# A change to a kernel

A Trainium2 kernel in raw Bass. Each change is traced through the code before it is run; then its result is given, and at the end why.

## The inputs

From the reference program:

~~~python
kernel_name = 'mk_prb_d1_jaxref_r8_c9dc63'
_drawn_inputs = setup_inputs
def setup_inputs(seed: int=0):
    np.random.seed(seed)
    _w = jnp.asarray
    def _L0_attn_setup():
        import jax, jax.numpy as jnp
        import numpy as np
        HEADS = 16
        SCALE = 8.0
        EPS = 1e-12
        def _l2norm(t):
            n = jnp.sqrt(jnp.sum(t * t, axis=-1, keepdims=True))
            return t / jnp.maximum(n, EPS)
        key = jax.random.key(seed)
        k0, k1, k2, k3, k4 = jax.random.split(key, 5)
        b, n, d = (1, 512, 128)
        w_scale = 1.0 / np.sqrt(d)
        return {'x': jax.random.normal(k0, (b, n, d), dtype=jnp.float32), 'Wq': jax.random.normal(k1, (d, d), dtype=jnp.float32) * w_scale, 'Wk': jax.random.normal(k2, (d, d), dtype=jnp.float32) * w_scale, 'Wv': jax.random.normal(k3, (d, d), dtype=jnp.float32) * w_scale, 'Wo': jax.random.normal(k4, (d, d), dtype=jnp.float32) * w_scale}
    _L0_attn_in = _L0_attn_setup()
    def _L0_ffn_setup():
        import jax, jax.numpy as jnp
        import numpy as np
        B, S, H, M, E, K = (4, 256, 128, 512, 8, 2)
        key = jax.random.key(seed)
        ks = jax.random.split(key, 6)
        x = jax.random.normal(ks[0], (B, S, H), dtype=jnp.float32)
        Wr = jax.random.normal(ks[1], (E, H), dtype=jnp.float32) * (1.0 / np.sqrt(H))
        W1 = jax.random.normal(ks[2], (E, M, H), dtype=jnp.float32) * np.sqrt(2.0 / (H + M))
        b1 = jax.random.normal(ks[3], (E, M), dtype=jnp.float32) * 1e-06
        W2 = jax.random.normal(ks[4], (E, H, M), dtype=jnp.float32) * np.sqrt(2.0 / (H + M))
        b2 = jax.random.normal(ks[5], (E, H), dtype=jnp.float32) * 1e-06
        return {'x': x, 'Wr': Wr, 'W1': W1, 'b1': b1, 'W2': W2, 'b2': b2}
    _L0_ffn_in = _L0_ffn_setup()
    _d = {'L0_attn_x': _L0_attn_in['x'], 'L0_attn_Wq': _L0_attn_in['Wq'], 'L0_attn_Wk': _L0_attn_in['Wk'], 'L0_attn_Wv': _L0_attn_in['Wv'], 'L0_attn_Wo': _L0_attn_in['Wo'], 'L0_ffn_Wr': _L0_ffn_in['Wr'], 'L0_ffn_W1': _L0_ffn_in['W1'], 'L0_ffn_b1': _L0_ffn_in['b1'], 'L0_ffn_W2': _L0_ffn_in['W2'], 'L0_ffn_b2': _L0_ffn_in['b2']}
    _x0 = _d['L0_attn_x']
    _d['L0_attn_x'] = jax.random.normal(jax.random.fold_in(jax.random.key(seed), 1), (16, 512, 128), dtype=_x0.dtype)
    del _x0
    return _d
def setup_inputs(seed=0):
    import zlib
    import numpy as np
    out = dict(_drawn_inputs(seed))
    spreads = {}
    factors = {}
    for name, (base, spread) in spreads.items():
        noise = np.random.default_rng([zlib.crc32(name.encode()), seed]).standard_normal(out[name].shape)
        drawn = base * np.exp(spread * noise) if base else spread * noise
        out[name] = jnp.asarray(drawn.astype(out[name].dtype))
    for name, factor in factors.items():
        out[name] = (out[name] * factor).astype(out[name].dtype)
    return out
~~~

## The kernel

This version passes the check below. Parts that the changes do not touch are left out, as marked.

~~~python
from contextlib import ExitStack
import concourse.bass as bass
from concourse import mybir
P = 128
ALU = mybir.AluOpType
ACT = mybir.ActivationFunctionType
AX = mybir.AxisListType
F32 = mybir.dt.float32
F16 = mybir.dt.float16
I32 = mybir.dt.int32
def build(nc, x, Wq, Wk, Wv, Wo, Wr, W1, b1, W2_, b2, out):
    NB, N, D = x.shape
    E, M, _ = W1.shape
    H, DH = 16, D // 16
    TB = N // P
    T = NB * TB
    QH, NQ = 4, H // 4
    MC = M // P
    TOPK = 2
    FJ = 2
    FT = FJ * P
    FSH = FT.bit_length() - 1
    FFN_TILES = (TOPK * NB * N + E * (FT - 1)) // FT
    SLOTS = FFN_TILES * FT
    HALF = NB // 2
    EARLY = (TOPK * HALF * N - E * (FT - 1) + FT - 1) // FT
    COVER = (TOPK * HALF * N + E * (FT - 1)) // FT
    RETURN0 = COVER + 2
    BACK0 = RETURN0 + 4
    MOVES = TB * TOPK
    MORE = MOVES + 1
    SENT = MOVES + MORE * (HALF - 1)
    LEAD = 4
    SCALE, NORM_EPS, LN_EPS = 8.0, 1e-12, 1e-5
    UP = 64.0
    NQK = 2 * H
    WV0, WEND = E + 2 * D, E + 3 * D
    B1C, W2C, B2C = M, M + MC, 2 * M + MC
    WX = B2C + D
    ST = 4 * TB
    SELECT = 11
    UN = 5
    UW = 1024
    PARTS = [(0, 0, P, P, N - P), (0, 0, 0, 0, P), (1, 1, P, P, N - P), (3, 1, 0, 3 * P, P), (2, 4, 0, 2 * P, 2 * P)]
    KEPT = [0, 2, 1, 3, 4]
    VW = 2 * DH + 2
    with ExitStack() as ctx:
        def sb(name, shape, dt=F32):
            return ctx.enter_context(nc.sbuf_tensor(name, shape, dt))
        def sem(name):
            return ctx.enter_context(nc.semaphore(name))
        def sems(names):
            return [sem(n) for n in names.split()]
        def pair(name):
            return [sem(f"{name}{s}") for s in range(2)]
        def dram(name, shape, dt=F32):
            return nc.dram_tensor(name, shape, dt).ap()
        xn_rows = dram("xn_rows", [NB, N, D])
        xn_cols = dram("xn_cols", [NB, D, N])
        slot_x = dram("slot_x", [SLOTS + E * FT, D])
        slot_y = dram("slot_y", [SLOTS, D])
        identf = sb("identf", [P, P])
        identh = sb("identh", [P, P], F16)
        before = sb("before", [P, P], F16)
        ones = sb("ones", [P, P], F16)
# ... lines 66 to 72 left out
        wexp = sb("wexp", [P, E, WX])
        b1n = sb("b1n", [E * MC, P])
        acc = sb("acc", [P, T, D])
        xs = sb("xs", [P, 2, 2, TB, D])
# ... lines 77 to 84 left out
        totals = xs[:, 0, 0].rearrange("p t d -> p (t d)").bitcast(F16)[:, 0:T * E].rearrange("p (c n) -> p c n", n=P)
        prob = sb("prob", [P, 2, UN, UW])
        flat_prob = prob[:].rearrange("p a u w -> p (a u w)")
        w1n = flat_prob[:, 0:M].rearrange("p (c d) -> p c d", c=MC)
        w2n = flat_prob[:, M:2 * M]
        sq = flat_prob[:, 2 * M:2 * M + 4 * TB * 2 * D].rearrange("p (a s t c) -> p a s t c", a=2, s=2, t=TB)
# ... lines 91 to 111 left out
        gate = sb("gate", [P, TOPK, T])
        tile_i = sb("tile_i", [P, FFN_TILES], I32)
        lastf = sb("lastf", [P, 4, E])
        last_i = sb("last_i", [P, E], I32)
# ... lines 116 to 118 left out
        dup = sb("dup", [P, TB, 2, H, 4 * DH], F16)
        qks = sb("qks", [P, 2, 2, NQ, N], F16)
        v = sb("v", [P, 2, TB * H, VW])
        rs = sb("rs", [P, N // 32, 2])
# ... lines 123 to 138 left out
        ys = flat_xs[:, 4 * FT:6 * FT].rearrange("p (s j d) -> p s j d", s=2, j=FJ)
        hs = flat_prob[:, 0:2 * MC * FT].rearrange("p (s c n) -> p s c n", s=2, c=MC)
        ws = flat_prob[:, 2 * MC * FT:2 * MC * FT + 2 * WX].rearrange("p (s w) -> p s w", s=2)
        assert 2 * MC * FT + 2 * WX <= UN * UW and D == P and NB * TB * E == 512
        psum = ctx.enter_context(nc.psum_tensor("psum", [P, 8, 512], F32))
        score = [psum[:, 2 * s:2 * s + 2, :].rearrange("p a b -> p (a b)") for s in range(2)]
# ... lines 145 to 147 left out
        ps_last = [ps_out, psum[:, 5, :]]
        ps_pick = psum[:, 5, 3 * D:3 * D + FFN_TILES]
        made, zero_made = sems("made zero_made")
        w_in, wv_in, acc_in, b1_in, b2_in, wn_in = sems("w_in wv_in acc_in b1_in b2_in wn_in")
# ... lines 152 to 164 left out
        qk_turned = [sem(f"qk_turned{t}") for t in range(TB)]
        scored, exp_done, masked, masked2 = sems("scored exp_done masked masked2")
        pv_done, o_evac, wo_in = sems("pv_done o_evac wo_in")
        rs_done, norm_done, ot_ready = sems("rs_done norm_done ot_ready")
        outp_done, added, idx_ready, combined, stored = sems("outp_done added idx_ready combined stored")
        rows_in, moved, xg_in, y_out = pair("rows_in"), pair("moved"), pair("xg_in"), pair("y_out")
        xgtr_done, xgt_ready, w1_ready, w2_ready, hid_done = sems("xgtr_done xgt_ready w1_ready w2_ready hid_done")
        gelu_done, y_done, ys_ready = sems("gelu_done y_done ys_ready")
        block = ctx.enter_context(nc.Block())
        def some(count):
            return not isinstance(count, int) or count > 0
        def counted_by(eng, count):
            return count if isinstance(count, int) else eng.to_reg(count)
        def known(i, value):
            return isinstance(i, int) and i == value
        def at(i, n=1):
            return slice(i, i + n) if isinstance(i, int) else bass.ds(i, n)
        def batch_rows(t, b):
            return t.rearrange("b (t p) d -> p (b t) d", p=P)[:, at(TB * b, TB), :]
        def batch_cols(b):
            return xn_cols.rearrange("b d n -> d b n")[:, at(b), :].rearrange("d b n -> d (b n)")
        def tile_rows(t, k):
            return t.rearrange("(u p) d -> p u d", p=P)[:, at(FJ * k, FJ), :]
        def stage_a(eng, step):
            for i in range(4):
                step(i, i % 2, i // 2)
            with eng.Fori(2, NB // 4 - 1) as j:
                step(2 * j, 0, j)
                step(2 * j + 1, 1, j)
            for i in range(NB // 2 - 2, NB // 2):
                step(i, i % 2, i // 2)
        def attention(eng, body, between, each=False):
            for b in range(HALF if each else 3):
                body(b, b % 2)
            if not each:
                with eng.Fori(1, HALF // 2 - 1) as i:
                    body(2 * i + 1, 1)
                    body(2 * i + 2, 0)
                body(HALF - 1, 1)
            between()
            body(HALF, 0, second=True)
            with eng.Fori(HALF // 2, NB // 2 - 2) as i:
                body(2 * i + 1, 1, second=True)
                body(2 * i + 2, 0, second=True)
            body(NB - 3, 1, second=True)
            body(NB - 2, 0, second=True)
            body(NB - 1, 1, second=True, last=True)
        def expert_tiles(eng, step):
            for k in range(4):
                step(k, k % 2)
            with eng.Fori(2, FFN_TILES // 2 - 1) as i:
                step(2 * i, 0)
                step(2 * i + 1, 1)
            for k in range(2 * (FFN_TILES // 2 - 1), FFN_TILES):
                step(k, k % 2)
        @block.sync
        def _(sp):
            def load_x(i, par):
                for s in range(2):
                    if some(2 * i + s - 3):
                        sp.wait_ge(xn_ready, 2 * i + s - 3)
                    sp.dma_start(xs[:, par, s], batch_rows(x, 2 * i + s)).then_inc(xs_in[par][s], 16)
            def load_weights(i):
                if some(2 * i):
                    sp.wait_ge(wtr_done, 2 * i)
                w1_e = W1.rearrange("e (c m) d -> m (e c) d", m=P)[:, at(MC * i, MC), :]
                sp.dma_start(w1n, w1_e).then_inc(wn_in, 16)
                w2_e = W2_.rearrange("e d m -> d e m")[:, at(i), :].rearrange("d e m -> d (e m)")
                sp.dma_start(w2n, w2_e).then_inc(wn_in, 16)
            def store(i, par):
                for s in range(2):
                    sp.wait_ge(xn_ready, 2 * i + s + 1)
                    sp.dma_start(batch_rows(xn_rows, 2 * i + s), xns[:, s]).then_inc(rows_out[s], 16)
                for s in range(2):
                    sp.wait_ge(xts_ready, 2 * i + s + 1)
                    sp.dma_start(batch_cols(2 * i + s), xts[:, par, s]).then_inc(cols_out[par][s], 16)
            def step(i, par, j):
                if not known(i, 0):
                    store(i - 1, 1 - par)
                load_weights(i)
                if not (known(i, NB // 2 - 2) or known(i, NB // 2 - 1)):
                    load_x(i + 2, par)
            load_x(0, 0)
            sp.dma_start(wall[:, 0:E], Wr.rearrange("e d -> d e"), allow_slow_non_contiguous=True).then_inc(w_in, 16)
            sp.dma_start(wall[:, E:E + D], Wq).then_inc(w_in, 16)
            sp.dma_start(wall[:, E + D:WV0], Wk).then_inc(w_in, 16)
# ... lines 251 to 253 left out
            def load_xt(b):
                if some(TB * b):
                    sp.wait_ge(proj_done, TB * b)
                sp.dma_start(xt[:], batch_cols(b)).then_inc(xt_in, 16)
# ... lines 258 to 274 left out
            def load_rows(m, j):
                if some(8 * MOVES * (m - j)):
                    sp.wait_ge(moved[j], 8 * MOVES * (m - j))
                sp.dma_start(rows[:, j, 0], batch_rows(xn_rows, m)).then_inc(rows_in[j], 16)
# ... lines 279 to 282 left out
            def turn_qk(b, t, par):
                tiles, units = counted_by(sp, TB * b + t + 1), counted_by(sp, UN * NQ * (b - 1))
                sp.wait_ge(made, 1)
                sp.wait_ge(dup_done, tiles)
                if some(b - 1):
                    sp.wait_ge(scored, units)
                sp.wait_ge(made, 1)
                to = qks[:, par].rearrange("p s q n -> p (s q) n")[:, :, t * P:(t + 1) * P]
                sp.dma_start_transpose(to, dup[:, t].rearrange("p s h c -> p (s h c)")).then_inc(qk_turned[t], 16)
# ... lines 292 to 299 left out
            def load_acc(first, tiles):
                acc_rows = x.rearrange("b (t p) d -> p (b t) d", p=P)
                sp.dma_start(acc[:, first:first + tiles, :], acc_rows[:, first:first + tiles, :]).then_inc(acc_in, 16)
            load_acc(0, T // 2)
            def store_out(m):
                sp.wait_ge(added, m + 1)
                sp.dma_start(batch_rows(out, m), acc[:, at(TB * m, TB), :]).then_inc(stored, 16)
            rows_at = {(1, 1): 2, (2, 1): 3, (3, 1): 4, (4, 1): 5, (5, 0): 6, (5, 3): 7, (6, 3): 8, (7, 3): 9}
            def rows_due(b, t):
                if (b, t) in rows_at:
                    load_rows(rows_at[b, t], rows_at[b, t] % 2)
            def load_tile(k, s):
                if some(k - 1):
                    sp.wait_ge(xgtr_done, k - 1)
                sp.dma_start(xg[:, s], tile_rows(slot_x, k)).then_inc(xg_in[s], 16)
            def first_tiles():
                for j in range(2):
                    sp.wait_ge(moved[j], 8 * MOVES * HALF)
                for k in range(2):
                    load_tile(k, k)
            def body(b, par, second=False, last=False):
                if not last:
                    for t in range(TB):
                        if not second:
                            rows_due(b, t)
                        if t == TB - 1 and known(b, HALF - 1):
                            first_tiles()
                        elif t == TB - 1 and not known(b, NB - 2):
                            load_xt(b + 2)
                        turn_qk(b + 1, t, 1 - par)
                if not second:
                    rows_due(b, TB)
                else:
                    if not known(b, HALF):
                        count = counted_by(sp, MOVES * (b - 1))
                        sp.wait_ge(made, 1)
                        sp.wait_ge(combined, count)
                        store_out(b - HALF - 1)
                        store_out(b - 2)
            def store_tile(k, s):
                sp.wait_ge(ys_ready, k + 1)
                sp.dma_start(tile_rows(slot_y, k), ys[:, s]).then_inc(y_out[s], 16)
            def between():
                load_tile(2, 0)
                def step(k, s):
                    if isinstance(k, int) and k + 3 == EARLY:
                        for j in range(2):
                            sp.wait_ge(moved[j], 8 * MOVES * NB)
                    if not isinstance(k, int) or k + 3 < FFN_TILES:
                        load_tile(k + 3, 1 - s)
                    if not known(k, 0):
                        store_tile(k - 1, 1 - s)
                    if known(k, 3):
                        load_xt(HALF + 1)
                    if isinstance(k, int) and k < 4:
                        load_acc(T // 2 + T // 8 * k, T // 8)
                    if isinstance(k, int) and k in (0, 3, 6, 9, 13, 16):
                        m = HALF + 2 + (0, 3, 6, 9, 13, 16).index(k)
                        load_rows(m, m % 2)
                for k in range(2 * ((EARLY - 1) // 2)):
                    step(k, k % 2)
                with sp.Fori((EARLY - 1) // 2, FFN_TILES // 2 - 1) as i:
                    step(2 * i, 0)
                    step(2 * i + 1, 1)
                for k in range(2 * (FFN_TILES // 2 - 1), FFN_TILES):
                    step(k, k % 2)
                store_tile(FFN_TILES - 1, (FFN_TILES - 1) % 2)
# ... lines 367 to 377 left out
        def _(pool):
# ... lines 379 to 433 left out
            def step(i, par, j):
                if not known(i, 0):
                    sum_squares(i - 1, 1 - par)
# ... lines 437 to 461 left out
            def exps_done(count):
                count = counted_by(pool, count)
                pool.wait_ge(made, 1)
                pool.wait_ge(exp_done, count)
            def mask_inner(n, w, u):
                exps_done(UN * n + u + 1)
                p = prob[:, w % 2, KEPT[u], :].rearrange("p (r a c) -> p r a c", r=2, c=P)[:, :, 0:2]
                pool.affine_select(out=p, in_=p, compare_op=ALU.is_ge, fill=0.0, base=0,
                                   pattern=[[0, 2], [0, 2], [1, P]], channel_multiplier=-1).then_inc(masked, 1)
            def mask_first(n, w):
                exps_done(UN * n + 3)
                p = prob[:, w % 2, 0:2, :].rearrange("p u (r c) -> p (u r) c", r=2)[:, :, 0:P]
                pool.affine_select(out=p, in_=p, compare_op=ALU.is_ge, fill=0.0, base=0,
                                   pattern=[[0, QH], [1, P]], channel_multiplier=-1).then_inc(masked, 1)
            def send(b, w, place):
                turn_of = [(w, place) for w in range(NQ) for place in ((0, 1, 2) if w == NQ - 1 else (0, 2))]
                if (w, place) in turn_of:
                    piece = MOVES + MORE * (b - 1) + turn_of.index((w, place))
                    move(piece // MOVES, piece // MOVES % 2, piece % MOVES, False)
            def body(b, par, second=False, last=False):
                if known(b, HALF):
                    for s in range(2):
                        pool.wait_ge(y_out[s], 16 * ((FFN_TILES + 1 - s) // 2))
                for w in range(NQ):
                    n = NQ * b + w
                    for half in range(2):
                        if half == 0:
                            mask_inner(n, w, 1)
                        else:
                            mask_first(n, w)
                            if not second and not known(b, 0):
                                send(b, w, 1)
                            mask_inner(n, w, 3)
                        slot = 2 * w + half
                        if known(b, 0) and slot == 3:
                            pool.wait_ge(routed, 1)
                            pool.wait_ge(padded, 16 * E)
                        if not second and not known(b, 0):
                            send(b, w, 0 if half == 0 else 2)
                            continue
                        order = [0], [1], [2], [3], [4], [5], [6], [7]
                        if known(b, 0):
                            order = [], [], [], [0, 1], [2, 3], [4, 5], [6], [7]
                        if last:
                            order = [0, 1], [2, 3], [4, 5], [6, 7], [], [], [], []
                        for o in order[slot]:
                            move(b, par, o, second)
            def at_tile(k, phase):
# ... lines 510 to 513 left out
                elif phase == 3:
                    count = counted_by(pool, MC * (k + 1))
                    pool.wait_ge(made, 1)
                    pool.wait_ge(gelu_done, count)
                else:
                    count = counted_by(pool, 2 * k + phase)
                    pool.wait_ge(made, 1)
                    pool.wait_ge(hid_done, count)
            def paced(m, j, k, back):
                if back:
                    beats = ((0, 0), (0, 2), (1, 0), (1, 1), (2, 0), (2, 1), (2, 3), (3, 1)) if j == 0 else \
                        ((0, 2), (1, 0), (1, 2), (1, 3), (2, 1), (2, 3), (3, 0), (3, 2))
                else:
                    beats = (0, 0), (0, 1), (0, 3), (1, 0), (1, 2), (1, 3), (2, 1), (2, 2)
                for o in range(MOVES):
                    tile, phase = beats[o]
                    if some(k + tile + 1):
                        at_tile(k + tile, phase)
                    move(m, j, o, back, early=back)
            def between():
                for piece in range(SENT, MOVES * NB):
                    beats = (0, 0), (0, 2), (0, 3), (1, 1), (1, 3), (2, 0), (2, 2)
                    at_beat = piece - SENT - LEAD
                    if some(at_beat + 1):
                        tile, phase = beats[at_beat % 7]
                        at_tile(3 * (at_beat // 7) + tile, phase)
                    move(piece // MOVES, piece // MOVES % 2, piece % MOVES, False)
                for s in range(2):
                    pool.wait_ge(y_out[s], 16 * ((COVER + 1 - s) // 2))
                for j in range(2):
                    paced(j, j, RETURN0 + 3 * j, True)
                with pool.Fori(1, HALF // 2) as i:
                    for j in range(2):
                        paced(2 * i + j, j, 7 * i + 3 * j + RETURN0, True)
            attention(pool, body, between, each=True)
        @block.scalar
        def _(act):
            def deviation(i):
                for s in range(2):
                    act.wait_ge(mv_ready, 2 * i + s + 1)
                    act.activation(std[:, s], mv[:, s, :, 1], ACT.Sqrt).then_inc(std_ready, 1)
            def squares(i, par, s):
                for t in range(TB):
                    tile = TB * (2 * i + s) + t
                    if t == 0 and some(2 * i + s - 3):
                        act.wait_ge(ss_ready, 2 * i + s - 3)
                    act.wait_ge(joint_done, tile + 1)
                    act.activation(sq[:, par, s, t, :], psum[:, 2 + t, E:WV0], ACT.Square)
                    act.copy(logits[:, at(tile), :], psum[:, 2 + t, 0:E].rearrange("p (a e) -> p a e", a=1))\
                        .then_inc(sq_ready, 1)
            def roots(i):
                for s in range(2):
                    act.wait_ge(ss_ready, 2 * i + s + 1)
                    act.activation(norms[:, at(TB * (2 * i + s), TB), :], sums[:, s], ACT.Sqrt, scale=1.0 / UP ** 2)\
                        .then_inc(norms_ready, 1)
            def step(i, par, j):
                for s in range(2):
                    act.wait_ge(tr_done, 2 * i + s + 1)
                    if some(16 * j):
                        act.wait_ge(cols_out[par][s], 16 * j)
                        act.wait_ge(joint_done, TB * (2 * i + s - 3))
                    act.copy(xts[:, par, s], psum[:, s, :]).then_inc(xts_ready, 1)
                if not (known(i, 0) or known(i, 1) or known(i, 2)):
                    roots(i - 3)
                if not known(i, 0):
                    squares(i - 1, 1 - par, 0)
                if not known(i, NB // 2 - 1):
                    deviation(i + 1)
                if not known(i, 0):
                    squares(i - 1, 1 - par, 1)
                for k in range(2):
                    act.wait_ge(wtr_done, 2 * i + k + 1)
                    w = wexp[:, at(i), k * W2C:k * W2C + M]
                    act.copy(w, psum[:, 6 + k, :].rearrange("p (a m) -> p a m", a=1)).then_inc(wt_ready, 1)
            deviation(0)
            stage_a(act, step)
            for s in range(2):
                squares(NB // 2 - 1, 1, s)
            for i in range(NB // 2 - 3, NB // 2):
                roots(i)
            def body(b, par, second=False, last=False):
                for q in range(NQ):
                    n = NQ * b + q
                    for u in range(UN):
                        act.wait_ge(scored, UN * n + u + 1)
                        if u == 0:
                            if some(n - 1):
                                act.wait_ge(pv_done, n - 1)
                        act.activation(prob[:, q % 2, KEPT[u], :], score[(q + u) % 2], ACT.Exp,
                                       scale=SCALE / UP ** 2).then_inc(exp_done, 1)
            def gelus(k, s):
                for c in range(MC):
                    if c % 2 == 0:
                        act.wait_ge(hid_done, 2 * k + c // 2 + 1)
                    if c == 0:
                        if some(k - 1):
                            act.wait_ge(y_done, k - 1)
                    act.activation(hs[:, s, c, :], psum[:, 2 * s + c // 2, (c % 2) * FT:(c % 2 + 1) * FT],
                                   ACT.Gelu, bias=ws[:, s, B1C + c:B1C + c + 1]).then_inc(gelu_done, 1)
            def between():
                act.wait_ge(selected, T // ST)
                act.activation(gapx[:, 0, :], gap[:], ACT.Exp).then_inc(gap_exp, 1)
                expert_tiles(act, gelus)
            attention(act, body, between)
        @block.tensor
        def _(pe):
            pe.wait_ge(made, 2)
            def joint(i, par):
                for s in range(2):
                    pe.wait_ge(xts_ready, 2 * i + s + 1)
                    for t in range(TB):
                        tile = TB * (2 * i + s) + t
                        if some(tile - TB + 1):
                            pe.wait_ge(sq_ready, tile - TB + 1)
                        pe.matmul(psum[:, 2 + t, 0:WV0], xts[:, par, s, t * P:(t + 1) * P], wall[:, 0:WV0],
                                  start=True, stop=True).then_inc(joint_done, 1)
            def step(i, par, j):
                for s in range(2):
# ... lines 632 to 642 left out
                if some(2 * i):
                    pe.wait_ge(wt_ready, 2 * i)
                for c in range(MC):
                    mm = pe.transpose(psum[:, 6, c * P:(c + 1) * P], w1n[:, c, :], identf[:])
                mm.then_inc(wtr_done, 1)
                for c in range(MC):
                    mm = pe.transpose(psum[:, 7, c * P:(c + 1) * P], w2n[:, c * P:(c + 1) * P], identf[:])
                mm.then_inc(wtr_done, 1)
            stage_a(pe, step)
            def project(b, t):
                tile = TB * b + t
                if t == 0:
                    pe.wait_ge(xt_in, 16 * (b + 1))
                if not known(b, 0):
                    if t == 1 and some(b - 2):
                        pe.wait_ge(added, b - 2)
                    pe.wait_ge(proj_evac, (tile, tile - 2, tile, tile - 2)[t])
                bank = psum[:, t, :] if known(b, 0) else ps_proj[t]
                pe.matmul(bank[:, 0:3 * D], xt[:, t * P:(t + 1) * P], wall[:, E:WEND],
                          start=True, stop=True).then_inc(proj_done, 1)
            pairs = [v[:, i].rearrange("p (m j) x -> p m (j x)", j=2) for i in range(2)]
            def scores(b, par, w, u):
                n = NQ * b + w
                if w == 0 and u == 0:
                    for t in range(TB):
                        pe.wait_ge(qk_turned[t], 16 * (b + 1))
                if some(UN * n + u - 1):
                    pe.wait_ge(exp_done, UN * n + u - 1)
                s = score[(w + u) % 2]
                q = 2 * (w // 2) + u // 2
                if u == 4:
                    parts = [(2 * (w // 2) + ch, 2, ch * 2 * P, 2 * P, 2 * P) for ch in range(2)]
                elif u % 2 == 0:
                    parts = [(q, 0, 0, 0, N)]
                else:
                    parts = [(q, 1, P, P, N - P), (q, 3, 0, 3 * P, P)]
                for q, kt, col, first, cols in parts:
                    for r in range(2):
                        g = 64 * r + 32 * (w % 2)
                        mm = pe.matmul(s[:, r * N + col:r * N + col + cols], qks[g:g + 32, par, 1, q, kt * P:(kt + 1) * P],
                                       qks[g:g + 32, par, 0, q, first:first + cols], start=True, stop=True)
                mm.then_inc(scored, 1)
            def weigh(b, par, w, parts):
                n, odd = NQ * b + w, w % 2
                for i in parts:
                    kt, slot, col, first, cols = PARTS[i]
                    if i == 0:
                        if not odd and some(2 * b + w // 2 - 1):
                            pe.wait_ge(o_evac, 2 * b + w // 2 - 1)
                        pe.wait_ge(exp_done, UN * n + 3)
                    if i == 1:
                        pe.wait_ge(masked, 3 * n + 2)
                    if i == 2:
                        pe.wait_ge(masked, 3 * n + 3)
                    if i == 4:
                        pe.wait_ge(masked2, n + 1)
                    for g in range(QH):
                        ch, r = g // 2, g % 2
                        u = slot if slot == 4 else slot + 2 * ch
                        c = r * N + col + (ch * cols if slot == 4 else 0)
                        pair = QH * (w // 2) + g
                        lhs = pairs[par][:, kt * H // 2 + pair, odd * (DH + 1):odd * (DH + 1) + VW]
                        mm = pe.matmul(ps_octet[w // 2][32 * g:32 * g + VW, first:first + cols], lhs,
                                       prob[:, w % 2, KEPT[u], c:c + cols], start=(i == 0 and not odd),
                                       stop=(i == 4 and odd == 1), skip_group_check=True)
                if parts[-1] == 4:
                    mm.then_inc(pv_done, 1)
            def out_project(b, projected):
                pe.wait_ge(ot_ready, b + 1)
                pe.wait_ge(proj_evac, projected)
                for t in range(TB):
                    mm = pe.matmul(ps_out[:, t * D:(t + 1) * D], ot[:, t * P:(t + 1) * P], wo[:],
                                   start=True, stop=True)
                mm.then_inc(outp_done, 1)
            pe.wait_ge(wv_in, 16)
            pe.wait_ge(xts_ready, NB)
            project(0, 0)
            project(0, 1)
            joint(NB // 2 - 1, 1)
            pe.wait_ge(sq_ready, T)
            project(0, 2)
            project(0, 3)
            pe.wait_ge(b1_in, 16)
            pe.wait_ge(wt_ready, 2 * (NB // 2))
            pe.transpose(psum[:, 6, 0:E * MC], b1n[:], identf[0:E * MC, 0:E * MC]).then_inc(btr_done, 1)
            pe.wait_ge(selected, T // ST)
            flat_both = both[:].rearrange("p t e -> p (t e)")
            for c in range(T * E // P):
                mm = pe.matmul(ps_o[:, c * P:(c + 1) * P], flat_both[:, c * P:(c + 1) * P], ones[:],
                               start=True, stop=True)
            mm.then_inc(counted, 1)
            pe.wait_ge(totals_read, 1)
            pe.wait_ge(later_ready, 1)
            for c in range(T * E // P):
                mm = pe.matmul(ps_o[:, E:2 * E], totals[:, c, :], residue[:], start=(c == 0), stop=(c == T * E // P - 1))
            for c in range(T * E // P // 2):
                mm = pe.matmul(ps_o[:, 0:E], totals[:, c, :], residue[:], start=(c == 0),
                               stop=(c == T * E // P // 2 - 1))
            mm.then_inc(counted, 1)
            pe.matmul(ps_pc, before[:], flat_both, start=True, stop=False)
            for c in range(T * E // P):
                mm = pe.matmul(ps_pc, totals[:, c, :], later[:, c].rearrange("p t e -> p (t e)"),
                               start=False, stop=(c == T * E // P - 1))
            mm.then_inc(placed, 1)
            pe.wait_ge(bt_ready, 1)
            pe.wait_ge(proj_evac, TB)
            def body(b, par, second=False, last=False):
                if known(b, HALF):
                    pe.wait_ge(gelu_done, MC * FFN_TILES)
                    pe.wait_ge(ys_ready, FFN_TILES)
                for w in range(NQ):
                    weighs = not (w == 0 and (known(b, 0) or known(b, HALF)))
                    before_this = (b, par, w - 1) if w else (b - 1, 1 - par, NQ - 1)
                    scores(b, par, w, 0)
                    if w == 0 and not last:
                        project(b + 1, 0)
                    elif w == 1 and not last:
                        project(b + 1, 1)
                    elif w == 2 and not last:
                        project(b + 1, 2)
                    elif w == 3 and not known(b, 0):
                        if known(b, 1):
                            pe.wait_ge(wo_in, 16 * 2 * QH)
                        out_project(b - 1, TB * (b + 1) if last else TB * (b + 2) - 1)
                    if known(b, 1) and w == 2:
                        pe.wait_ge(pick_ready, 1)
                        pe.wait_ge(proj_evac, TB * (b + 1) + 2)
                        pe.matmul(ps_pick, pick[:], identh[:, 0:FFN_TILES], start=True, stop=True).then_inc(picked, 1)
                    scores(b, par, w, 1)
                    if weighs:
                        if w == 1:
                            pe.wait_ge(proj_evac, TB * (b + 1))
                            if known(b, 0):
                                pe.wait_ge(routed, 1)
                        weigh(*before_this, [0])
                    scores(b, par, w, 2)
                    if weighs:
                        weigh(*before_this, [1, 2])
                    scores(b, par, w, 3)
                    if w == 2 and not last:
                        if known(b, 1):
                            pe.wait_ge(plan_ready, 1)
                        project(b + 1, 3)
                    elif weighs:
                        weigh(*before_this, [3, 4])
                    scores(b, par, w, 4)
                    if w == 2 and not last:
                        weigh(*before_this, [3, 4])
            def between():
                weigh(HALF - 1, 1, NQ - 1, range(5))
                pe.wait_ge(o_evac, 2 * HALF - 1)
                pe.wait_ge(proj_evac, TB * (HALF + 1))
                def turn_x(k, s):
                    pe.wait_ge(xg_in[s], 8 * (k - s) + 16)
                    if some(k - 1):
                        pe.wait_ge(xgt_ready, k - 1)
                    for j in range(FJ):
                        mm = pe.transpose(psum[:, 4 + s, j * P:(j + 1) * P], xg[:, s, j, :], identf[:])
                    mm.then_inc(xgtr_done, 1)
                def hidden(k, s):
                    pe.wait_ge(xgt_ready, k + 1)
                    pe.wait_ge(w1_ready, k + 1)
                    if some(MC * (k - 1)):
                        pe.wait_ge(gelu_done, MC * (k - 1))
                    for c in range(MC):
                        mm = pe.matmul(psum[:, 2 * s + c // 2, (c % 2) * FT:(c % 2 + 1) * FT],
                                       ws[:, s, c * P:(c + 1) * P], xgt[:, s, :], start=True, stop=True)
                        if c % 2:
                            mm.then_inc(hid_done, 1)
                def outputs(k, s):
                    if known(k, 0):
                        pe.wait_ge(added, HALF - 1)
                    if known(k, 1):
                        pe.wait_ge(o_evac, 2 * HALF)
                    pe.wait_ge(w2_ready, k + 1)
                    pe.wait_ge(gelu_done, MC * (k + 1))
                    if some(k - 1):
                        pe.wait_ge(ys_ready, k - 1)
                    for j in range(FJ):
                        for c in range(MC):
                            mm = pe.matmul(psum[:, 6 + s, j * D:(j + 1) * D], hs[:, s, c, j * P:(j + 1) * P],
                                           ws[:, s, W2C + c * D:W2C + (c + 1) * D],
                                           start=(c == 0), stop=(c == MC - 1))
                    mm.then_inc(y_done, 1)
                turn_x(0, 0)
                def step(k, s):
                    if not isinstance(k, int) or k + 1 < FFN_TILES:
                        turn_x(k + 1, 1 - s)
                    hidden(k, s)
                    if not known(k, 0):
                        outputs(k - 1, 1 - s)
                expert_tiles(pe, step)
                outputs(FFN_TILES - 1, (FFN_TILES - 1) % 2)
            attention(pe, body, between)
            weigh(NB - 1, 1, NQ - 1, range(5))
            pe.wait_ge(added, NB - 1)
            for h in range(2):
                pe.wait_ge(ot_ready, NB + h)
                for t in range(TB // 2 * h, TB // 2 * (h + 1)):
                    mm = pe.matmul(ps_last[h][:, t * D:(t + 1) * D], ot[:, t * P:(t + 1) * P], wo[:],
                                   start=True, stop=True)
                mm.then_inc(outp_done, 1)
        @block.vector
        def _(dve):
            back_t = back[:].rearrange("p (a e) -> p a e", a=1).broadcast_to([P, ST, E])
            def by_expert(ap):
                return ap.rearrange("p (t a) -> p t a", a=1).broadcast_to([P, ST, E])
            def select(h, c):
                tiles = at(ST * h, ST)
                src = spent[:] if c else logits[:, tiles, :]
                k = SELECT * h + 6 * c
                if c == 0:
                    count = counted_by(dve, ST * (h + 1))
                    dve.wait_ge(made, 1)
                    dve.wait_ge(sq_ready, count)
                    if some(h):
# ... lines 859 to 914 left out
            def step(i, par, j):
                normalise(i, par)
                if not known(i, NB // 2 - 1):
                    statistics(i + 1, 1 - par, j + par)
                if known(i, 3):
                    dve.wait_ge(made, 3)
                if par == 1 and not known(i, 1):
                    select(j - 1, 0)
                if par == 0 and not (known(i, 0) or known(i, 2)):
                    select(j - 2, 1)
# ... lines 925 to 932 left out
            def next_step():
                nonlocal steps
                steps += 1
                return steps
            def scale_of(b):
                if some(TB * b):
                    dve.wait_ge(qn_done, TB * b)
                dve.tensor_scalar(rnb[:], norms[:, at(TB * b, TB), :], NORM_EPS / UP, None, ALU.max)\
                    .then_inc(rn_done, 1)
                dve.wait_ge(rn_done, 2 * b + 1)
                dve.reciprocal(rnb[:], rnb[:]).then_inc(rn_done, 1)
            def prepare(b, par, t):
# ... lines 945 to 959 left out
                def twice(ap):
                    return ap.rearrange("p h (a d) -> p h a d", a=1).broadcast_to([P, H, 2, DH])
# ... lines 962 to 966 left out
                dve.tensor_tensor(k_to[:, :, 1, :, :], k32, k_to[:, :, 0, :, :], ALU.subtract).then_inc(dup_done, 1)
                if t == 0 and some(NQ * (b - 1)):
                    dve.wait_ge(pv_done, NQ * (b - 1))
                dve.tensor_copy(v[:, par, t * H:(t + 1) * H, 0:DH], bank[:, 2 * D:3 * D].rearrange("p (h d) -> p h d", d=DH))\
                    .then_inc(proj_evac, 1)
# ... lines 972 to 986 left out
            def stepped(ins):
                ins.then_inc(r_step, 1)
                dve.wait_ge(r_step, next_step())
# ... lines 990 to 1029 left out
                def of_half(ap):
                    return ap[:, h:h + 1, :].broadcast_to([P, T // 2, E])
# ... lines 1032 to 1045 left out
            def pick_tiles():
                stepped(dve.tensor_scalar(past[:], ends[:].rearrange("p c e -> p (c e)"), tile_at[:], None, ALU.is_le))
                stepped(dve.tensor_tensor(past[:], past[:], weight[:], ALU.mult))
                stepped(dve.tensor_reduce(expert[:], past[:], AX.X, ALU.add))
                dve.tensor_scalar(pick[:], ones[:], expert[:], None, ALU.mult).then_inc(pick_ready, 1)
            def write_plan():
                dve.wait_ge(picked, 1)
                dve.tensor_copy(tile_i[:], ps_pick).then_inc(plan_ready, 1)
            def mask2(n, q):
                dve.wait_ge(exp_done, UN * (n + 1))
                p = prob[:, q % 2, QH, :].rearrange("p (g c) -> p g c", g=QH)[:, :, 0:P]
                dve.tensor_tensor(p, p, causal[:].rearrange("p (a c) -> p a c", a=1).broadcast_to([P, QH, P]), ALU.mult)\
                    .then_inc(masked2, 1)
# ... lines 1059 to 1075 left out
            def turn_divided(b):
                dve.wait_ge(norm_done, 2 * b + 2)
                if some(b):
                    dve.wait_ge(outp_done, b)
                dve.transpose(ot, divided).then_inc(ot_ready, 1)
            def add_attention(b, combines):
                dve.wait_ge(outp_done, b + 1)
                if some(combines):
                    dve.wait_ge(combined, combines)
                if known(b, 0):
                    dve.wait_ge(acc_in, 16)
                a = acc[:, at(TB * b, TB), :]
                dve.tensor_tensor(a, ps_out.rearrange("p (t d) -> p t d", t=TB), a, ALU.add).then_inc(added, 1)
# ... lines 1089 to 1103 left out
            def body(b, par, second=False, last=False):
                for w in range(NQ):
                    n = NQ * b + w
                    if w == 0:
                        if not last:
                            scale_of(b + 1)
                        if not (known(b, 0) or known(b, HALF)):
                            mask2(n - 1, NQ - 1)
                        if not last:
                            prepare(b + 1, 1 - par, 0)
                    elif w == 1:
                        if not (known(b, 0) or known(b, HALF)):
                            divide(b - 1, 1)
                            turn_divided(b - 1)
                        mask2(n - 1, 0)
                        if not last:
                            prepare(b + 1, 1 - par, 1)
                    elif w == 2:
                        mask2(n - 1, 1)
                        if not last:
                            prepare(b + 1, 1 - par, 2)
                    else:
                        if not last:
                            prepare(b + 1, 1 - par, 3)
                        mask2(n - 1, 2)
                        divide(b, 0)
                    if second and not known(b, HALF) and w in (1, 3):
                        combine(b - 1, 1 - par, range(MOVES // 4 * (w - 1), MOVES // 4 * (w + 1)))
                    if w == 3 and not known(b, 0):
                        add_attention(b - 1, MOVES * b if second else 0)
                    if last and w == 3:
                        combine(b, par, range(2))
                    if known(b, 0) and w == 3:
                        pick_tiles()
                    if known(b, 1) and w == 1:
                        write_plan()
            def between():
                dve.wait_ge(b2_in, 16)
                dve.wait_ge(bt_ready, 1)
                dve.wait_ge(wt_ready, 2 * (NB // 2))
                dve.wait_ge(pv_done, NQ * HALF - 1)
                def copy_w1(k, s):
                    e = dve.value_load(tile_i[0:1, at(k)], min_val=0, max_val=E - 1)
                    if some(k - 1):
                        dve.wait_ge(hid_done, 2 * (k - 1))
                        dve.wait_ge(gelu_done, MC * (k - 1))
                    dve.tensor_copy(ws[:, s:s + 1, 0:W2C], wexp[:, at(e), 0:W2C]).then_inc(w1_ready, 1)
                    return e
                def copy_w2(k, s, e):
                    if some(k - 1):
                        dve.wait_ge(y_done, k - 1)
                        dve.wait_ge(ys_ready, k - 1)
                    dve.tensor_copy(ws[:, s:s + 1, W2C:WX], wexp[:, at(e), W2C:WX]).then_inc(w2_ready, 1)
                def copy_x(k, s):
                    dve.wait_ge(xgtr_done, k + 1)
                    if some(2 * (k - 1)):
                        dve.wait_ge(hid_done, 2 * (k - 1))
                    dve.tensor_copy(xgt[:, s, :], psum[:, 4 + s, 0:FT]).then_inc(xgt_ready, 1)
                def copy_y(k, s):
                    dve.wait_ge(y_done, k + 1)
                    if some(8 * (k - s)):
                        dve.wait_ge(y_out[s], 8 * (k - s))
                    bias = ws[:, s:s + 1, B2C:WX].broadcast_to([P, FJ, D])
                    dve.tensor_tensor(ys[:, s], psum[:, 6 + s, 0:FT].rearrange("p (j d) -> p j d", j=FJ), bias, ALU.add)\
                        .then_inc(ys_ready, 1)
                def share_gates():
                    dve.wait_ge(gap_exp, 1)
                    dve.tensor_scalar(gapx[:, 1], gapx[:, 0], 1.0, None, ALU.add).then_inc(r_step, 1)
                    dve.wait_ge(r_step, next_step())
                    dve.reciprocal(gate[:, 0], gapx[:, 1]).then_inc(r_step, 1)
                    dve.wait_ge(r_step, next_step())
                    dve.tensor_tensor(gate[:, 1], gate[:, 0], gapx[:, 0], ALU.mult).then_inc(r_step, 1)
                    dve.wait_ge(r_step, next_step())
# ... lines 1177 to 1180 left out
                def step(k, s):
                    more = not isinstance(k, int) or k + 1 < FFN_TILES
                    if more:
                        e = copy_w1(k + 1, 1 - s)
                        copy_x(k + 1, 1 - s)
                    if not known(k, 0):
                        copy_y(k - 1, 1 - s)
                    if more:
                        copy_w2(k + 1, 1 - s, e)
# ... lines 1190 to 1234 left out
            def add_half(h):
                dve.wait_ge(outp_done, NB + h)
                if h == 0:
                    dve.wait_ge(combined, MOVES * NB)
                first = TB * (NB - 1) + TB // 2 * h
                a = acc[:, first:first + TB // 2, :]
                whole = ps_last[h].rearrange("p (t d) -> p t d", t=TB)
                dve.tensor_tensor(a, whole[:, TB // 2 * h:TB // 2 * (h + 1), :], a, ALU.add).then_inc(added, 1)
# ... lines 1243 to 1247 left out
_INS = ["L0_attn_x", "L0_attn_Wq", "L0_attn_Wk", "L0_attn_Wv", "L0_attn_Wo", "L0_ffn_Wr", "L0_ffn_W1", "L0_ffn_b1",
        "L0_ffn_W2", "L0_ffn_b2"]
def kernel(**inputs):
# ... lines 1251 to 1255 left out
    for name in _INS:
        a = _np.ascontiguousarray(inputs[name])
        arrays[f"in_{name}"] = a
        args.append(nc.dram_tensor(f"in_{name}", a.shape, mybir.dt.from_np(a.dtype), kind="ExternalInput").ap())
    shape = arrays["in_L0_attn_x"].shape
    args.append(nc.dram_tensor("out_0", shape, F32, kind="ExternalOutput").ap())
# ... lines 1262 to 1265 left out
~~~

## The check

Each version is built for the chip and then run in the instruction-level simulator with its race detector on. The run must end, and the outputs must be finite and agree with the reference within bounds. A version can fail by a data race, a semaphore race, a deadlock, NaN or inf, wrong values, a read of memory that it has not written, or a refusal by the build. The simulator fills memory that was never written with NaN and refuses most reads of bytes that still belong to an earlier tile.

## Change 1, to the kernel above

~~~diff
--- before.py
+++ after.py
@@ -41,7 +41,7 @@
     SELECT = 11
     UN = 5
     UW = 1024
-    PARTS = [(0, 0, P, P, N - P), (0, 0, 0, 0, P), (1, 1, P, P, N - P), (3, 1, 0, 3 * P, P), (2, 4, 0, 2 * P, 2 * P)]
+    PARTS = [(0, 0, 0, 0, N), (1, 1, P, P, N - P), (3, 1, 0, 3 * P, P), (2, 4, 0, 2 * P, 2 * P)]
     KEPT = [0, 2, 1, 3, 4]
     VW = 2 * DH + 2
     with ExitStack() as ctx:
@@ -596,6 +596,8 @@
                     n = NQ * b + q
                     for u in range(UN):
                         act.wait_ge(scored, UN * n + u + 1)
+                        if known(b, HALF) and q == 0 and u < 2:
+                            act.wait_ge((y_done, ys_ready)[u], FFN_TILES)
                         if u == 0:
                             if some(n - 1):
                                 act.wait_ge(pv_done, n - 1)
@@ -689,12 +691,10 @@
                     if i == 0:
                         if not odd and some(2 * b + w // 2 - 1):
                             pe.wait_ge(o_evac, 2 * b + w // 2 - 1)
-                        pe.wait_ge(exp_done, UN * n + 3)
+                        pe.wait_ge(masked, 3 * n + 2)
                     if i == 1:
-                        pe.wait_ge(masked, 3 * n + 2)
-                    if i == 2:
                         pe.wait_ge(masked, 3 * n + 3)
-                    if i == 4:
+                    if i == 3:
                         pe.wait_ge(masked2, n + 1)
                     for g in range(QH):
                         ch, r = g // 2, g % 2
@@ -704,8 +704,8 @@
                         lhs = pairs[par][:, kt * H // 2 + pair, odd * (DH + 1):odd * (DH + 1) + VW]
                         mm = pe.matmul(ps_octet[w // 2][32 * g:32 * g + VW, first:first + cols], lhs,
                                        prob[:, w % 2, KEPT[u], c:c + cols], start=(i == 0 and not odd),
-                                       stop=(i == 4 and odd == 1), skip_group_check=True)
-                if parts[-1] == 4:
+                                       stop=(i == 3 and odd == 1), skip_group_check=True)
+                if parts[-1] == 3:
                     mm.then_inc(pv_done, 1)
             def out_project(b, projected):
                 pe.wait_ge(ot_ready, b + 1)
@@ -748,12 +748,13 @@
             pe.wait_ge(proj_evac, TB)
             def body(b, par, second=False, last=False):
                 if known(b, HALF):
-                    pe.wait_ge(gelu_done, MC * FFN_TILES)
                     pe.wait_ge(ys_ready, FFN_TILES)
                 for w in range(NQ):
                     weighs = not (w == 0 and (known(b, 0) or known(b, HALF)))
                     before_this = (b, par, w - 1) if w else (b - 1, 1 - par, NQ - 1)
-                    scores(b, par, w, 0)
+                    begun = known(b, HALF) and w == 0
+                    if not begun:
+                        scores(b, par, w, 0)
                     if w == 0 and not last:
                         project(b + 1, 0)
                     elif w == 1 and not last:
@@ -768,7 +769,8 @@
                         pe.wait_ge(pick_ready, 1)
                         pe.wait_ge(proj_evac, TB * (b + 1) + 2)
                         pe.matmul(ps_pick, pick[:], identh[:, 0:FFN_TILES], start=True, stop=True).then_inc(picked, 1)
-                    scores(b, par, w, 1)
+                    if not begun:
+                        scores(b, par, w, 1)
                     if weighs:
                         if w == 1:
                             pe.wait_ge(proj_evac, TB * (b + 1))
@@ -777,19 +779,19 @@
                         weigh(*before_this, [0])
                     scores(b, par, w, 2)
                     if weighs:
-                        weigh(*before_this, [1, 2])
+                        weigh(*before_this, [1])
                     scores(b, par, w, 3)
                     if w == 2 and not last:
                         if known(b, 1):
                             pe.wait_ge(plan_ready, 1)
                         project(b + 1, 3)
                     elif weighs:
-                        weigh(*before_this, [3, 4])
+                        weigh(*before_this, [2, 3])
                     scores(b, par, w, 4)
                     if w == 2 and not last:
-                        weigh(*before_this, [3, 4])
+                        weigh(*before_this, [2, 3])
             def between():
-                weigh(HALF - 1, 1, NQ - 1, range(5))
+                weigh(HALF - 1, 1, NQ - 1, range(4))
                 pe.wait_ge(o_evac, 2 * HALF - 1)
                 pe.wait_ge(proj_evac, TB * (HALF + 1))
                 def turn_x(k, s):
@@ -832,9 +834,12 @@
                     if not known(k, 0):
                         outputs(k - 1, 1 - s)
                 expert_tiles(pe, step)
+                pe.wait_ge(gelu_done, MC * FFN_TILES)
+                scores(HALF, 0, 0, 0)
+                scores(HALF, 0, 0, 1)
                 outputs(FFN_TILES - 1, (FFN_TILES - 1) % 2)
             attention(pe, body, between)
-            weigh(NB - 1, 1, NQ - 1, range(5))
+            weigh(NB - 1, 1, NQ - 1, range(4))
             pe.wait_ge(added, NB - 1)
             for h in range(2):
                 pe.wait_ge(ot_ready, NB + h)
~~~

### Trace

1. Hunks in order.
 - `PARTS`: five entries become four. The pieces `(0,0,P,P,N-P)` and `(0,0,0,0,P)` merge into `(0,0,0,0,N)`. `prob` and `ps_octet` are touched.
 - ACT `body`: at `HALF`, q=0, new waits on `y_done` (u=0) and `ys_ready` (u=1), both for `FFN_TILES`.
 - `weigh`: part 0 waits `masked` 3n+2 instead of `exp_done` 5n+3. Part 1 waits 3n+3, part 3 waits `masked2`. The stop flag and `pv_done` move to index 3.
 - PE `body`: the `gelu_done` wait goes, scores 0 and 1 are skipped at `HALF`, w=0, and the part lists are renumbered.
 - PE `between`: `range(4)`, then a `gelu_done` wait and `scores(HALF,0,0,0)` and `(…,1)` before the last `outputs`. The tail call also becomes `range(4)`.

2. Coverage of the merged piece. With u = 0 + 2*ch, part 0 reads `KEPT[0]`=0 and `KEPT[2]`=1. With c = r*512, it reads columns 0:512 or 512:1024 of a 1024-wide slot. Scores for even u below 4 use `(q, 0, 0, 0, N)`, so ACT writes every one of those columns. The output `first:first + cols` is 0:512, which is 2 KiB per partition. The Trainium skill's PSUM page allows 512 fp32 in one bank, and the TensorE page allows 512 moving columns. The old pieces together covered the same 512 columns, so the shape is legal and the sum is the same.

3. Start flag. Each g writes 18 partitions (`VW` = 2*8+2) from 32*g, one quadrant each. The PSUM page says a first matmul clears the bank over only the quadrants it writes, so the four starts do not clear one another. Even w starts with part 0 over all columns; its later parts and all odd parts accumulate. No part precedes part 0, because every list begins at 0 and continues 1, then 2,3.

4. Does part 0 see masked data? `mask_first` writes `prob[:, w % 2, 0:2, :]`, exactly slots 0 and 1, after `exps_done(UN * n + 3)`. Pool increments `masked` in the order inner(1), first, inner(3), giving 3n+1, 3n+2, 3n+3. For n=0, part 0 waits for 2; for n=31, for 95; for n=63, for 191. The removed exp wait is implied, since Pool waited for it before the counted increment.

5. Remaining parts. New part 1 is slot 1: u = 1 and 3, slots 2 and 3, masked by `mask_inner` and complete at 3n+3. New part 2 reads the same slots later on the same queue. New part 3 is slot 4. DVE's `mask2` waits `exp_done` 5(n+1) and increments `masked2`, and the renumbered `if i == 3` waits for it. `pv_done` follows only lists ending in 3: `[2, 3]` and `range(4)`. There is still one increment per n.

6. Does the earlier wait form a cycle? In `body`, weigh part 0 of n-1 now waits for `masked` 3(n-1)+2 before `scores(...,2)` of n. Pool's `mask_first(n-1)` needs exp 5(n-1)+3. `scores` u=1 of n already waits `exp_done` 5n, so that exp is done. Pool may stand in a move before that mask.
 - b=0, n=2: at slot 3 Pool waits `routed` and `padded`. PE itself waits `routed` at w=1, so that closes before w=3.
 - b=3: piece 32 belongs to m=4 and falls at (3,0), before `mask_first`. SP issues `load_rows(4)` at (3,1), after `turn_qk(4,0)`, which needs `project(4,0)` from w=0 of that body. PE waits on this mask only in the next body.
 - b=5: piece 48 (m=6) falls at (2,0) and is loaded at (5,0). SP needs the turns of body 4, fed by projections already issued.
 - b=7: piece 64 (m=8) falls at (1,0) and is loaded at (6,3), after `turn_qk(7,2)`.
 None needs unit 2 of the current n. The waits inside `move` are left out and are not guessed at.

7. Second half, last body. Pool does moves `[0, 1]` after `mask_inner`, before `mask_first`. Apart from `combine(b, par, range(2))` in the last body, the printed order of DVE combines trails by one batch, and nothing printed makes them need `scores(n,2)`. The `combine` and `move` bodies are partly left out, so this closes on the printed lines only.

8. Early scores, PSUM. FFN_TILES = (16384+2040)//256 = 71, so the last tile is k=70, s=0. `scores(8,0,0,0)` writes banks 0-1 and u=1 writes banks 2-3. Hidden layers use the same banks, read by ACT's gelus. Could a gelu still be reading? The added `pe.wait_ge(gelu_done, MC * FFN_TILES)` is 284, all of them. The following `outputs(70)` writes bank 6 and is disjoint. DVE reads only banks 4-7 in this phase.

9. Early scores, operands and counts. They wait `qk_turned[t]` 144. SP issues `turn_qk(8,t,0)` in body 7, before its `between`. `turn_qk(9)` needs `dup_done` from `project(9,t)`, issued later, and targets `qks[:, 1]`. The `exp_done` waits are 159 and 160, and batches 0-7 give 160. `scored` becomes 161 and 162 once, since `begun` removes both from `body`. Unit 2 then waits for exp 161 before reusing banks 0-1.

10. Can ACT now overwrite FFN buffers early? `hs` holds elements 0:2048 of `prob`; `ws` starts at 2048 with WX=1156 and ends at 4360. Exp u=0 writes 0:1024, which is `hs[:, 0]`, read by `outputs(70)` issued after the scores. The new `y_done` 71 wait holds it back. Exp u=1 writes slot 2 (2048:3072), including W1 and W2 of tile 70, also covered by `y_done`. Exp u=2 writes `hs[:, 1]`, read by `outputs(69)`.

11. The bias of tile 70 sits at 2048+1028 = 3076:3204, in slot 3, read by DVE's `copy_y(70)`. Exp u=3 writes slot 3 after u=1's `ys_ready` 71 wait on the same queue. The bias of tile 69 at 4232:4360 lies in slot 4 and is covered by the same count. DVE's last writes of `ws` precede `outputs(70)` through `w2_ready`.

12. New deadlock at the boundary? PE: gelu 284 needs `y_done` 69 at most, already issued as `outputs(68)`. Scores u=0 and u=1 need no new exp. `outputs(70)` follows. ACT waits `scored` 161, then `y_done` 71, then `ys_ready` 71. `copy_y(70)` needs `y_out[0]` 560 = 35 stores of even tiles, which SP issues without ACT's exps. PE's body then waits `ys_ready` 71 before `project(9,0)`, keeping the projection banks clear of DVE reads. The chain advances.

13. Forecast: a pass. The riskiest new access is ACT's exp over `hs[:, 0]` while `outputs(70)` may be reading it. The line `act.wait_ge((y_done, ys_ready)[u], FFN_TILES)` closes it. The residual doubt is a hidden wait inside `move` that could meet the earlier `masked` wait.

Verdict before the run: it passes the check (chance of passing: 92 in 100).

### Result

The version passed the check. It also gave the right result on a Trainium2 chip.

## Why change 1 passed

A near version failed with a data race:

~~~text
RaceCondition: Single-core race (core 0)
WRITE(prob) without proper synchronization with prior op READ(prob) which is PE instruction #2290, but this WRITE is only synchronized with PE instructions through #2285.
Prior Instruction I-5875 :  PE Matmult wait:S[ys_ready]>=69 out=[dt.float32@psum_set+3072:[[4096, 128], [1, 128]]] in=[dt.float32@prob_set+2564:[[10240, 128], [1, 128]], dt.float32@prob_set:[[10240, 128], [1, 128]]] start_tensor_calc=True stop_tensor_calc=False tile_size=(128, 128) tile_position=(0, 0) 
[cut]
~~~

From that version to this one:

~~~diff
--- before.py
+++ after.py
@@ -597,4 +597,6 @@
                     for u in range(UN):
                         act.wait_ge(scored, UN * n + u + 1)
+                        if known(b, HALF) and q == 0 and u < 2:
+                            act.wait_ge((y_done, ys_ready)[u], FFN_TILES)
                         if u == 0:
                             if some(n - 1):
~~~

The easiest place to break was the overlap of the early scores with the last expert tile. PE now issues `scores(HALF, 0, 0, 0)` and `(…, 1)` before `outputs(FFN_TILES - 1, …)`, so `scored` reaches 161 while tile 70 has still to read `hs[:, 0]`, elements 0:1024 of `prob`. ACT's exp of unit 0 writes exactly those elements. The wait on `y_done` for 71 holds that exp until the last `outputs` is complete, and the wait on `ys_ready` for 71 protects the bias at 3076:3204 from later exps.

The near version lacks both waits. Its message names the read: output at 3072 is bank 6, `prob_set+2564` is W2 in `ws[:, 0]`, `prob_set` is `hs[:, 0]`, and `ys_ready` 69 fits k=70. The write is cut off; it is likely the exp of unit 0. Unit 1 has four matmuls, which fits the gap between #2285, likely unit 0's last, and #2290.

The deciding rule comes from code and message: a wait on `scored` covers PE work only up to the matmul that increments it, not `outputs` issued later. In the version before the change, PE waited `ys_ready` 71 before any score of batch `HALF`, so `scored` 161 implied that the reads were over.

The trace in hindsight. The forecast was right. Step 10 decided it: it found the exp over `hs[:, 0]` and the `y_done` wait that closes it, which is the near version's fault. Step 11 closed the bias with `ys_ready`. Its slots and ranges recount correctly, as do 71 tiles, `y_out` 560, `scored` 161 and `masked` 95 and 191.

One small slip is in step 10: slot 2 "(2048:3072), including W1 and W2 of tile 70". W2 spans 2564:3076, so its last four elements lie in slot 3. The same `y_done` wait covers them.

Steps 6 and 7 rested partly on `move` and `combine`, which are left out. The pass settles that no wait there made a cycle with the earlier `masked` wait in the checked run.

To carry over. When scores are issued ahead of the last reader of a buffer that the exps overwrite, check that the exp's engine waits for a count that implies that reader's completion, because the score's semaphore no longer implies it.
